# A change to a kernel

A Trainium2 kernel in raw Bass for eight cores. Each change is traced through the code before it is run; then its result is given, and at the end why.

## The inputs

From the reference program:

~~~python
kernel_name = 'mk_recurrent_d1_jaxref_2048_b49f12'
def setup_inputs(seed: int = 0):
    np.random.seed(seed)
    _w = jnp.asarray
    def _L0_attn_setup():
        import jax, jax.numpy as jnp
        import numpy as np
        Q_HEADS = 32
        KV_HEADS = 8
        HEAD_DIM = 64
        D_MODEL = 2048
        BATCH = 1
        SEQ = 2048
        def _alibi_bias(n, g, dtype):
            pos = jnp.arange(n)
            rel = -jnp.abs(pos[None, :] - pos[:, None]).astype(dtype)
            slopes = 2.0 ** (-jnp.arange(g, dtype=dtype) / g)
            return slopes[None, :, None, None, None] * rel[None, None, None]
        key = jax.random.key(seed)
        ks = jax.random.split(key, 6)
        s = 0.02
        return {'hidden_states': jax.random.normal(ks[0], (BATCH, SEQ, D_MODEL), jnp.float32), 'Wq': jax.random.normal(ks[1], (D_MODEL, D_MODEL), jnp.float32) * s, 'bq': jnp.zeros((D_MODEL,), jnp.float32), 'Wk': jax.random.normal(ks[2], (HEAD_DIM * KV_HEADS, D_MODEL), jnp.float32) * s, 'bk': jnp.zeros((HEAD_DIM * KV_HEADS,), jnp.float32), 'Wv': jax.random.normal(ks[3], (HEAD_DIM * KV_HEADS, D_MODEL), jnp.float32) * s, 'bv': jnp.zeros((HEAD_DIM * KV_HEADS,), jnp.float32), 'Wo': jax.random.normal(ks[4], (D_MODEL, D_MODEL), jnp.float32) * s}
    _L0_attn_in = _L0_attn_setup()
    def _L0_ffn_setup():
        import jax, jax.numpy as jnp
        import numpy as np
        from jax import lax
        TOP_K = 2
        NORM_TOPK = True
        W_SCALE = 0.02
        key = jax.random.key(seed)
        k1, k2, k3, k4 = jax.random.split(key, 4)
        B, S, D = (4, 2048, 2048)
        E, H = (8, 1408)
        x = jax.random.normal(k1, (B, S, D), dtype=jnp.float32)
        gate_up_proj = jax.random.normal(k2, (E, 2 * H, D), dtype=jnp.float32) * W_SCALE
        down_proj = jax.random.normal(k3, (E, D, H), dtype=jnp.float32) * W_SCALE
        router_w = jax.random.normal(k4, (E, D), dtype=jnp.float32) * W_SCALE
        return {'x': x, 'gate_up_proj': gate_up_proj, 'down_proj': down_proj, 'router_w': router_w}
    _L0_ffn_in = _L0_ffn_setup()
    _d = {
        "L0_attn_hidden_states": _L0_attn_in["hidden_states"],
        "L0_attn_Wq": _L0_attn_in["Wq"],
        "L0_attn_bq": _L0_attn_in["bq"],
        "L0_attn_Wk": _L0_attn_in["Wk"],
        "L0_attn_bk": _L0_attn_in["bk"],
        "L0_attn_Wv": _L0_attn_in["Wv"],
        "L0_attn_bv": _L0_attn_in["bv"],
        "L0_attn_Wo": _L0_attn_in["Wo"],
        "L0_ffn_gate_up_proj": _L0_ffn_in["gate_up_proj"],
        "L0_ffn_down_proj": _L0_ffn_in["down_proj"],
        "L0_ffn_router_w": _L0_ffn_in["router_w"],
    }
    _x0 = _d["L0_attn_hidden_states"]
    _d["L0_attn_hidden_states"] = jax.random.normal(jax.random.fold_in(jax.random.key(seed), 1), (4, 4096, 2048), dtype=_x0.dtype)
    del _x0
    return _d
~~~

## The kernel

This version passes the check below. Parts that the changes do not touch are left out, as marked.

~~~python
import contextlib
import numpy as np
import concourse.bass as bass
import concourse.mybir as mybir
from concourse.bass_utils import run_bass_kernel_spmd
F32 = mybir.dt.float32
BF16 = mybir.dt.bfloat16
I32 = mybir.dt.int32
AF = mybir.ActivationFunctionType
ALU = mybir.AluOpType
AX = mybir.AxisListType.X
D = 2048
S = 4096
NB = 4
OWN = 2048
NTOK = 2304
NT = NTOK // 128
NG = 4
NE = 8
NH = 1408
EPS = 1e-5
BIGC = 65536.0
SLOPES = [2.0 ** (-g / NG) for g in range(NG)]
WIN = [104, 124, 148, 176]
TABW = 128 + 2 * max(WIN)
NSLOT = 64
NUNIT = 4 * NSLOT
LEAD = 5
LAG = 3
NEB = 4
NBLK = 23
NSUB = 2 * NBLK
C_IDX, C_IDXB, C_KT, C_LT = 0, 128, 256, 320
C_BC = 384
C_OFG = C_BC + NBLK * 8
C_P = C_OFG + 22
C_TOK = C_P + 1
C_TRI = C_TOK + 16
NRC = C_TRI + 128
def unit_of(i):
    s = i // 4
    o = s // 4
    return o, s % 4, i % 4, o // 4, o % 4
def pieces(g, c, u):
    w = WIN[g]
    q0, q1 = max(0, 128 * u - w), min(512, 128 * u + 128 + w)
    out = [(4 * c + u, q0, q1 - q0, 0)]
    rel, e0, e1 = [(-1, 0, w), (-2, 0, w - 128), (5, 640 - w, 512), (4, 512 - w, 512)][u]
    if e1 > e0 and 4 * c + rel >= 0:
        out.append((4 * c + rel, e0, e1 - e0, q1 - q0))
    return out
def pv_parts(g, c, u):
    out, w = [], WIN[g]
    front = min(512, 128 * u + w) if u else 0
    for kb, q0, n, col in pieces(g, c, u):
        cut = min(max(front, q0), q0 + n)
        for a, b in ((q0, cut), (cut, q0 + n)):
            if b > a:
                out.append([kb, a, b - a, col + a - q0, u == 0 and not out, False])
        front = max(front, q0 + n)
    out[-1][5] = u == 3
    return out
def columns(g, c, u):
    return sum(p[2] for p in pieces(g, c, u))
def build_program():
    nc = bass.Bass("TRN2", target_bir_lowering=False)
    X = nc.dram_tensor("X", [NTOK, D], F32, kind="ExternalInput").ap()
    WQ = nc.dram_tensor("WQ", [16, 128, 16, 128], F32, kind="ExternalInput").ap()
    WK = nc.dram_tensor("WK", [4, 128, 16, 128], F32, kind="ExternalInput").ap()
    WV = nc.dram_tensor("WV", [128, 16, 512], F32, kind="ExternalInput").ap()
    WO = nc.dram_tensor("WO", [4, 128, 16, 512], F32, kind="ExternalInput").ap()
    BQ = nc.dram_tensor("BQ", [128, 16], F32, kind="ExternalInput").ap()
    BK = nc.dram_tensor("BK", [128, 4], F32, kind="ExternalInput").ap()
    BV = nc.dram_tensor("BV", [128, 512], F32, kind="ExternalInput").ap()
    GUP = nc.dram_tensor("GUP", [NE * 22 * 128, 2048], F32, kind="ExternalInput").ap()
    DWN = nc.dram_tensor("DWN", [NE * 11 * 128, 2048], F32, kind="ExternalInput").ap()
    RC = nc.dram_tensor("RC", [128, NRC], F32, kind="ExternalInput").ap()
    RTR = nc.dram_tensor("RTR", [128, 16, 8], F32, kind="ExternalInput").ap()
    EYE = nc.dram_tensor("EYE", [128, 128], F32, kind="ExternalInput").ap()
    TAB = nc.dram_tensor("TAB", [NG, 128, 4, TABW], F32, kind="ExternalInput").ap()
    OUT = nc.dram_tensor("OUT", [OWN, D], F32, kind="ExternalOutput").ap()
    XN = nc.dram_tensor("XN", [OWN, D], BF16, kind="Internal").ap()
    TOK = nc.dram_tensor("TOK", [NSUB * 128, 1], I32, kind="Internal").ap()
    YD = nc.dram_tensor("YD", [NSUB * 128, D], F32, kind="Internal").ap()
    SPS = nc.dram_tensor("SPS", [16, 128, D], BF16, kind="Internal").ap()
    es = contextlib.ExitStack()
    with es:
        sem = lambda name: es.enter_context(nc.semaphore(name))
        sems = lambda name, n: [sem(f"{name}{i}") for i in range(n)]
        alloc = lambda st: (lambda name, shape, dt: st.enter_context(nc.sbuf_tensor(name, shape, dt)))
        sConst, sEye, sRtr = sem("sConst"), sem("sEye"), sem("sRtr")
        sX = sems("sX", 3)
        sOne = sem("sOne")
        sVar = sem("sVar")
        sStd = sem("sStd")
# ... lines 96 to 105 left out
        sKs = sem("sKs")
        sKn = sem("sKn")
        sKr = sem("sKr")
        sVc = sem("sVc")
        sWq = sems("sWq", 2)
        sQ = sem("sQ")
        sQe = sem("sQe")
        sQs = sem("sQs")
        sQn = sem("sQn")
        sQr = sem("sQr")
        sNegc = sem("sNegc")
        sTab = sems("sTab", 2)
        sSc = sem("sSc")
        sEx = sem("sEx")
        sMv = sem("sMv")
        sPv = sem("sPv")
        sHs = sem("sHs")
        sLn = sem("sLn")
        sRz = sem("sRz")
        sAo = sem("sAo")
        sWO = sems("sWO", 2)
        sO = sem("sO")
# ... lines 128 to 158 left out
        sSB = sems("sSB", 2)
        sCm = sem("sCm")
        sGb = sem("sGb")
        sOut = sem("sOut")
        sOS = sems("sOS", 2)
        sBar = sem("sBar")
        sbuf = alloc(es)
        eye = sbuf("eye", [128, 128], BF16)
        eyef = sbuf("eyef", [8, 8], F32)
        halfones = sbuf("halfones", [128, 2, 128], BF16)
        bq8 = sbuf("bq8", [128, 16], F32)
        bk_sb = sbuf("bk_sb", [128, 4], F32)
        negc = sbuf("negc", [128, NSLOT], F32)
        hc = sbuf("hc", [128, NSLOT], F32)
        hs = sbuf("hs", [128, NSLOT], F32)
        qm = sbuf("qm", [128, NSLOT, 2], F32)
        kq = sbuf("kq", [128, 4, 5, 2], F32)
        kmx = sbuf("kmx", [128, 4, 2], F32)
        kmh = sbuf("kmh", [128, 4, 2], F32)
        gd = sbuf("gd", [128, 6, 4, 2], F32)
        rtr = sbuf("rtr", [128, 16, 8], BF16)
        L = sbuf("L", [128, 16, 8], F32)
        tokz = sbuf("tokz", [NSUB, 128], I32)
        tokid = sbuf("tokid", [128, 16], I32)
        w12 = sbuf("w12", [128, 2, 16], F32)
        slot_i = sbuf("slot_i", [128, 2, 16], I32)
        toki = sbuf("toki", [128, NSUB], I32)
        ig = sbuf("ig", [128, NBLK, 22], I32)
        idw = sbuf("idw", [128, NBLK, 11], I32)
        pp = [es.enter_context(nc.psum_tensor(f"pp{i}", [128, 2, 512], F32)) for i in range(4)]
        es1 = contextlib.ExitStack()
# ... lines 190 to 192 left out
        wq = sbuf1("wq", [128, 2, 16, 128], BF16)
        sq = sbuf1("sq", [128, 2, 512], BF16)
        es2 = contextlib.ExitStack()
        sbuf2 = alloc(es2)
# ... lines 197 to 219 left out
        eb = sbuf1("eb", [128, NEB, 2, TABW], BF16)
        rz = sbuf1("rz", [128, 512], F32)
# ... lines 222 to 230 left out
        aoT = qT
# ... lines 232 to 255 left out
        bank = lambda i: pp[i // 2][:, i % 2, :]
# ... lines 257 to 260 left out
        chunk_n = lambda g: 128 * len(chunk_tiles[g])
        xt_chunk = lambda g, k: xnT[:, k, g * 512:g * 512 + 512] if g < 4 else nxT[:, k, :]
        def xt_tile(T):
            return xnT[:, :, T * 128:(T + 1) * 128] if T < 16 else nxT[:, :, (T - 16) * 128:(T - 15) * 128]
        def barrier(e, n):
            e.nop().then_inc(sBar, 1)
            e.wait_ge(sBar, 5 * n)
        def sp_program(e):
            def load(T):
                if T >= 3:
                    e.wait_ge(sXn, T - 2)
                e.dma_start(out=xbuf[:, T % 3, :], in_=X[T * 128:(T + 1) * 128, :]).then_inc(sX[T % 3], 16)
# ... lines 273 to 292 left out
            e.dma_start(out=toki[:], in_=TOK.rearrange("(j p) o -> p (j o)", p=128),
                        allow_slow_non_contiguous=True).then_inc(sTi, 16)
            for i in range(64):
                n, m = i // 16, i % 16
# ... lines 297 to 314 left out
        def sp_moe(e):
            for b in range(NBLK):
                for j in range(2):
                    e.wait_ge(sYe, b * 8 + j * 4 + 4)
                    r0 = (2 * b + j) * 128
                    e.dma_start(out=YD[r0:r0 + 128, :], in_=yb[:, j, :]).then_inc(sYs[j], 16)
            e.wait_ge(sYs[0], 16 * NBLK)
            e.wait_ge(sYs[1], 16 * NBLK)
        def sp_out(e, i):
            e.wait_ge(sOut, i + 1)
            e.dma_start(out=OUT[i * 128:(i + 1) * 128, :], in_=outb[:, i % 2, :]).then_inc(sOS[i % 2], 16)
        def pool_program(e):
# ... lines 327 to 334 left out
            e.wait_ge(sVe, NT)
            e.wait_ge(sKr, 20)
            e.wait_ge(sLc, 4)
            e.wait_ge(sXS[0], 96)
# ... lines 339 to 344 left out
            for c in range(2):
                for i in range(16):
                    e.indirect_dma_start(
                        out=TOK, out_offset=bass.IndirectOffsetOnAxis(ap=slot_i[:, c, i:i + 1], axis=0),
                        in_=tokid[:, i:i + 1], in_offset=None).then_inc(sSc2, 16)
            for o in range(2, 16):
                e.wait_ge(sQ, 4 * (o - 1))
                e.dma_start(out=wq[:, o % 2, :, :], in_=WQ[o]).then_inc(sWq[o % 2], 16)
                if o in (7, 11):
                    g = (o + 1) // 4
                    e.wait_ge(sMv, 64 * (g - 1))
                    e.dma_start(out=tab[:, g % 2, :, :], in_=TAB[g]).then_inc(sTab[g % 2], 16)
            e.wait_ge(sQ, NSLOT)
            for n in range(2):
                e.dma_start(out=woT[:, n, :, :], in_=WO[n]).then_inc(sWO[n], 16)
# ... lines 360 to 362 left out
            e.wait_ge(sIdx, 1)
            e.wait_ge(sAo, NSLOT)
            pool_tokens(e, 0)
            pool_gates(e, 0, last_gup)
# ... lines 367 to 382 left out
        def pool_tokens(e, b):
            for j in range(2):
                e.indirect_dma_start(out=xg[:, j, :], out_offset=None, in_=XN,
                                     in_offset=bass.IndirectOffsetOnAxis(ap=toki[:, 2 * b + j:2 * b + j + 1], axis=0)
                                     ).then_inc(sXg, 16)
        def pool_gates(e, b, last_gup):
            for hg in range(11):
                if b:
                    e.wait_ge(sGU, (b - 1) * 11 + hg + 1)
                for hf in range(2):
                    c = 2 * hg + hf
                    e.indirect_dma_start(
                        out=gupw[:, hg, hf * 2048:(hf + 1) * 2048], out_offset=None, in_=GUP,
                        in_offset=bass.IndirectOffsetOnAxis(ap=ig[:, b, c:c + 1], axis=0),
                        bounds_check=last_gup, oob_is_err=False).then_inc(sGW[hg], 16)
        def pool_moe(e, last_gup, last_dwn):
            for b in range(NBLK):
# ... lines 400 to 404 left out
                for k in range(11):
                    if b and k == 0:
                        e.wait_ge(sDn, 8 * b)
                    e.indirect_dma_start(
                        out=dwnw[:, k, :], out_offset=None, in_=DWN,
                        in_offset=bass.IndirectOffsetOnAxis(ap=idw[:, b, k:k + 1], axis=0),
                        bounds_check=last_dwn, oob_is_err=False).then_inc(sDW[k], 16)
        def pe_transpose_tile(e, T):
            e.wait_ge(sXn, T + 1)
            for hf in range(2):
                j = 2 * T + hf
                if j >= 2:
                    e.wait_ge(sTe, j - 1)
                for kk in range(8):
                    k = hf * 8 + kk
                    mm = e.transpose(bankh(j % 2)[:, kk * 128:(kk + 1) * 128],
                                     xnb[:, T % 3, k * 128:(k + 1) * 128], eye[:])
                mm.then_inc(sTp, 1)
        def pe_v(e, T):
            if T == 0:
                e.wait_ge(sWv, 64)
            e.wait_ge(sTe, 2 * T + 2)
            if T >= 2:
                e.wait_ge(sVe, T - 1)
            if T % 4 == 0 and 1 <= T // 4 <= 4:
                e.wait_ge(sLe, T // 4)
            if T % 4 == 1 and 1 <= T // 4 <= 4:
                e.wait_ge(sLc, T // 4)
            xt = xt_tile(T)
            for k in range(16):
                mm = e.matmul(bank(2 + T % 2), xt[:, k, :], wv[:, k, :], start=(k == 0), stop=(k == 15))
            mm.then_inc(sV, 1)
        def pe_k(e, g, m):
            j = 4 * g + m
            if g == 0:
                e.wait_ge(sWk[m], 16)
            if j >= 2:
                e.wait_ge(sKe, j - 1)
            for k in range(16):
                mm = e.matmul(bank(4 + m % 2)[:, 0:chunk_n(g)], wk[:, m, k, :], xt_chunk(g, k),
                              start=(k == 0), stop=(k == 15))
            mm.then_inc(sK, 1)
        def pe_knorm(e, g, m):
            j = 4 * g + m
            e.wait_ge(sKs, j + 1)
            if j:
                e.wait_ge(sKr, j)
            n = chunk_n(g)
            e.matmul(bank(6)[:, 0:n], halfones[:, 0, :], sq[:, j % 2, 0:n], start=True, stop=True)
            e.matmul(bank(7)[:, 0:n], halfones[:, 1, :], sq[:, j % 2, 0:n], start=True, stop=True).then_inc(sKn, 1)
        def pe_logits(e, g):
            e.wait_ge(sVe, 4 * g + 3)
            if g == 0:
                e.wait_ge(sRtr, 16)
            for k in range(16):
                mm = e.matmul(bank(2)[0:8, :], rtr[:, k, :], xnT[:, k, g * 512:(g + 1) * 512],
                              start=(k == 0), stop=(k == 15))
            mm.then_inc(sLg, 1)
        def pe_logits_turn(e, g):
            e.wait_ge(sLe, g + 1)
            e.wait_ge(sVe, 4 * g + 4)
            for i in range(4):
                mm = e.transpose(bank(3)[:, i * 8:(i + 1) * 8], lgf[0:8, i * 128:(i + 1) * 128], eyef[0:8, 0:8])
            mm.then_inc(sLt, 1)
        def pe_ranks(e):
            e.wait_ge(sRm, 1)
            rk = bank(0)[:, 0:128].rearrange("p (i x) -> p i x", i=16)
            e.matmul(rk, trib[:], mskb[:], start=True, stop=False)
            for j in range(15):
                e.matmul(rk[:, j + 1:16, :], oneb[:], mskb[:, j, :].unsqueeze(1).to_broadcast([128, 15 - j, 8]),
                         start=False, stop=(j == 14))
            for i in range(16):
                mm = e.matmul(bank(1)[:, 0:8], oneb[:], mskb[:, i, :], start=(i == 0), stop=(i == 15))
            mm.then_inc(sRk, 1)
        def pe_q(e, s, k0, k1):
            o, c = s // 4, s % 4
            if k0 == 0:
                if c == 0:
                    e.wait_ge(sWq[o % 2], 16 * (o // 2 + 1))
                if s:
                    e.wait_ge(sQr, s)
                else:
                    e.wait_ge(sKr, 20)
            for k in range(k0, k1):
                mm = e.matmul(bank(6), wq[:, o % 2, k, :], xnT[:, k, c * 512:(c + 1) * 512],
                              start=(k == 0), stop=(k == 15))
            if k1 == 16:
                mm.then_inc(sQ, 1)
        def pe_qnorm(e, s):
            e.wait_ge(sQs, s + 1)
            e.matmul(bank(6), halfones[:, 0, :], sq[:, s % 2, :], start=True, stop=True)
            e.matmul(bank(7), halfones[:, 1, :], sq[:, s % 2, :], start=True, stop=True).then_inc(sQn, 1)
        def pe_scores(e, i):
            o, c, u, g, pr = unit_of(i)
            if i >= 2:
                e.wait_ge(sEx, i - 1)
            if u == 0:
                e.wait_ge(sQe, i // 4 + 1)
            for kb, q0, n, col in pieces(g, c, u):
                for hh in range(2):
                    r = slice(64 * hh, 64 * hh + 64)
                    mm = e.matmul(pp[i % 2][:, hh, col:col + n], kT[r, pr, kb * 128:(kb + 1) * 128],
                                  qT[r, o, c * 512 + q0:c * 512 + q0 + n], start=True, stop=True)
            mm.then_inc(sSc, 1)
        def pe_pv(e, i):
            o, c, u, g, pr = unit_of(i)
            e.wait_ge(sMv, i + 1)
            if u == 0 and i:
                e.wait_ge(sAo, i // 4)
            for kb, q0, n, col, first, last in pv_parts(g, c, u):
                for hh in range(2):
                    mm = e.matmul(pp[2][:, hh, q0:q0 + n],
                                  v[:, kb, pr, hh:hh + 2, :].rearrange("p a b -> p (a b)"),
                                  eb[:, i % NEB, hh, col:col + n], start=first, stop=last)
            mm.then_inc(sPv, 1)
        def pe_program(e):
            e.wait_ge(sEye, 16)
            pe_transpose_tile(e, 0)
            e.wait_ge(sOne, 1)
            e.wait_ge(sConst, 64)
            for g in range(5):
                for T in chunk_tiles[g]:
                    if T + 1 < NT:
                        pe_transpose_tile(e, T + 1)
                    pe_v(e, T)
                pe_k(e, g, 0)
                pe_k(e, g, 1)
                pe_knorm(e, g, 0)
                pe_k(e, g, 2)
                pe_knorm(e, g, 1)
                if g < 4:
                    pe_logits(e, g)
                pe_k(e, g, 3)
                pe_knorm(e, g, 2)
                if g < 4:
                    pe_logits_turn(e, g)
                pe_knorm(e, g, 3)
            for s in range(LEAD):
                pe_q(e, s, 0, 16)
                if s == 1:
                    pe_ranks(e)
                if s + 1 < LEAD:
                    pe_qnorm(e, s)
            e.wait_ge(sSlot, 1)
            for i in range(NUNIT + LAG):
                s, u = i // 4, i % 4
                if i < NUNIT:
                    pe_scores(e, i)
                if u == 1 and s + LEAD - 1 < NSLOT:
                    pe_qnorm(e, s + LEAD - 1)
                if s + LEAD < NSLOT:
                    if u == 2:
                        pe_q(e, s + LEAD, 0, 4)
                    if u == 3:
                        pe_q(e, s + LEAD, 4, 16)
                if i >= LAG:
                    pe_pv(e, i - LAG)
            e.wait_ge(sAo, NSLOT)
            for i in range(64):
                n, m = i // 16, i % 16
                if m == 0:
                    e.wait_ge(sWO[n % 2], 16 * (n // 2 + 1))
                if i >= 4:
                    e.wait_ge(sOe, i - 3)
                for t in range(16):
                    mm = e.matmul(bank(i % 4), aoT[:, t, m * 128:(m + 1) * 128], woT[:, n % 2, t, :],
                                  start=(t == 0), stop=(t == 15))
                mm.then_inc(sO, 1)
            barrier(e, 1)
            pe_moe(e)
        def pe_tokens(e, b):
            e.wait_ge(sXg, 32 * (b + 1))
            for q in range(4):
                tb = b * 4 + q
                if tb >= 2:
                    e.wait_ge(sTc, tb - 1)
                for kk in range(4):
                    for j in range(2):
                        k = q * 4 + kk
                        mm = e.transpose(bankh(6 + tb % 2)[:, kk * 256 + j * 128:kk * 256 + j * 128 + 128],
                                         xg[:, j, k * 128:(k + 1) * 128], eye[:])
                mm.then_inc(sTb, 1)
        def pe_moe(e):
            pe_tokens(e, 0)
            for b in range(NBLK):
                e.wait_ge(sTc, 4 * (b + 1))
                for hg in range(11):
# ... lines 592 to 595 left out
                    for k in range(16):
                        e.matmul(bank(gi % 3)[:, 0:256], gupw[:, hg, k * 256:k * 256 + 128], xTb[:, k, :],
                                 start=(k == 0), stop=False)
                        mm = e.matmul(bank(gi % 3)[:, 256:512], gupw[:, hg, k * 256 + 128:k * 256 + 256], xTb[:, k, :],
                                      start=False, stop=(k == 15))
                    mm.then_inc(sGU, 1)
                if b + 1 < NBLK:
                    pe_tokens(e, b + 1)
                e.wait_ge(sHe, 11 * (b + 1))
                for j in range(2):
                    for n in range(4):
# ... lines 607 to 609 left out
                        for k in range(11):
                            if j == 0 and n == 0:
                                e.wait_ge(sDW[k], 16 * (b + 1))
                            mm = e.matmul(bank(3 + d % 3), he[:, k, j * 128:(j + 1) * 128],
                                          dwnw[:, k, n * 512:(n + 1) * 512], start=(k == 0), stop=(k == 10))
                        mm.then_inc(sDn, 1)
        def act_std(e, T):
            e.wait_ge(sVar, T + 1)
            e.activation(stat[:, T, 2:3], stat[:, T, 1:2], AF.Sqrt).then_inc(sStd, 1)
        def act_turned(e, T):
            xt = xt_tile(T)
            for hf in range(2):
                j = 2 * T + hf
                e.wait_ge(sTp, j + 1)
                e.activation(xt[:, hf * 8:hf * 8 + 8, :],
                             bankh(j % 2).rearrange("p (a b) -> p a b", a=8), AF.Identity).then_inc(sTe, 1)
        def act_exp(e, i):
            o, c, u, g, pr = unit_of(i)
            n = columns(g, c, u)
            e.wait_ge(sSc, i + 1)
            if i >= NEB:
                e.wait_ge(sPv, i - NEB + 1)
            if i % 16 == 0:
                e.wait_ge(sNegc, o + 1)
                e.activation(hs[:, 4 * o:4 * o + 4], hc[:, 4 * o:4 * o + 4], AF.Exp).then_inc(sHs, 1)
            e.activation(eb[:, i % NEB, :, 0:n], pp[i % 2][:, :, 0:n], AF.Exp,
                         bias=negc[:, i // 4:i // 4 + 1]).then_inc(sEx, 1)
        def act_recip(e, s):
            e.wait_ge(sPv, 4 * s + 4)
            e.wait_ge(sHs, s // 4 + 1)
            if s:
                e.wait_ge(sAo, s)
            e.activation(rz[0:64, :], pp[2][64:128, 0, :], AF.Ln, scale=hs[64:128, s:s + 1])
            e.activation(rz[64:128, :], pp[2][0:64, 1, :], AF.Ln, scale=hs[0:64, s:s + 1]).then_inc(sLn, 1)
            e.wait_ge(sLn, s + 1)
            e.activation(rz[:], rz[:], AF.Exp, bias=hc[:, s:s + 1], scale=-1.0).then_inc(sRz, 1)
        def act_program(e):
            for T in range(3):
                act_std(e, T)
            act_turned(e, 0)
            e.wait_ge(sConst, 64)
            for g in range(5):
                n = chunk_n(g)
                for T in chunk_tiles[g]:
                    if T + 1 < NT:
                        act_turned(e, T + 1)
                    if T + 3 < NT:
                        act_std(e, T + 3)
                for m in range(4):
                    j = 4 * g + m
                    kd = kT[:, m, g * 512:g * 512 + n]
                    e.wait_ge(sK, j + 1)
                    e.activation(kd, bank(4 + m % 2)[:, 0:n], AF.Identity, bias=bk_sb[:, m:m + 1]).then_inc(sKe, 1)
                    e.wait_ge(sKe, j + 1)
                    if j >= 2:
                        e.wait_ge(sKn, j - 1)
                    e.activation(sq[:, j % 2, 0:n], kd, AF.Square).then_inc(sKs, 1)
            e.wait_ge(sGp, 1)
            e.activation(w12[:, 0, :], rv[:, 6, :], AF.Sigmoid).then_inc(sSg, 1)
            for i in range(NUNIT + LAG):
                s, u = i // 4, i % 4
                if i < NUNIT:
                    act_exp(e, i)
                if u == 2 and s:
                    act_recip(e, s - 1)
            for i in range(64):
                e.wait_ge(sO, i + 1)
                if i >= 8:
                    e.wait_ge(sSm[i % 8], 16 * (i // 8))
                e.activation(sm[:, i % 8, :], bank(i % 4), AF.Identity).then_inc(sOe, 1)
            barrier(e, 1)
            for b in range(NBLK):
                for hg in range(11):
                    gi = b * 11 + hg
                    e.wait_ge(sGU, gi + 1)
                    if gi >= 2:
                        e.wait_ge(sHe, gi - 1)
                    e.activation(silu_t[:, gi % 2, :], bank(gi % 3)[:, 0:256], AF.Silu).then_inc(sSi, 1)
                for j in range(2):
                    for n in range(4):
                        d = b * 8 + j * 4 + n
                        e.wait_ge(sDn, d + 1)
                        if b and n == 0:
                            e.wait_ge(sYs[j], 16 * b)
                        e.activation(yb[:, j, n * 512:(n + 1) * 512], bank(3 + d % 3), AF.Identity).then_inc(sYe, 1)
            for i in range(16):
                e.wait_ge(sCm, i + 1)
                e.activation(gbuf[:, i % 2, :], gbuf[:, i % 2, :], AF.Silu).then_inc(sGb, 1)
        chain = [0]
        def link(e, ins):
            ins.then_inc(sVc, 1)
            chain[0] += 1
            e.wait_ge(sVc, chain[0])
        def dve_stats(e, T):
            e.wait_ge(sX[T % 3], 16 * (T // 3 + 1))
            for i in range(4):
                bn = e.bn_stats(st6[:, T % 2, i, :], xbuf[:, T % 3, i * 512:(i + 1) * 512])
            link(e, bn)
            link(e, e.bn_aggr(stat[:, T, 0:2], st6[:, T % 2].rearrange("p a b -> p (a b)")))
            e.tensor_scalar(stat[:, T, 1:2], stat[:, T, 1:2], EPS, None, ALU.add).then_inc(sVar, 1)
        def dve_norm(e, T):
            e.wait_ge(sStd, T + 1)
            link(e, e.reciprocal(stat[:, T, 3:4], stat[:, T, 2:3]))
            link(e, e.scalar_tensor_tensor(stat[:, T, 4:5], stat[:, T, 0:1], -1.0, stat[:, T, 3:4],
                                           ALU.mult, ALU.mult))
            if T >= 3:
                e.wait_ge(sTp, 2 * (T - 2))
                e.wait_ge(sXS[T % 3], 16 * (T // 3))
            e.tensor_scalar(xnb[:, T % 3, :], xbuf[:, T % 3, :], stat[:, T, 3:4], stat[:, T, 4:5],
                            ALU.mult, ALU.add).then_inc(sXn, 1)
        def dve_v(e, T):
            e.wait_ge(sV, T + 1)
            e.tensor_tensor(v[:, T, :, 0:3:2, :], bank(2 + T % 2).rearrange("p (a c b) -> p a c b", a=4, c=2),
                            bvb[:].rearrange("p (a c b) -> p a c b", a=4, c=2), ALU.add).then_inc(sVe, 1)
        def dve_kmax(e, g, m):
            e.wait_ge(sKn, 4 * g + m + 1)
            e.tensor_reduce(kq[:, m, g, :], pp[3][:, :, 0:chunk_n(g)], axis=AX, op=ALU.max).then_inc(sKr, 1)
        def dve_q(e, s):
            o, c = s // 4, s % 4
            dst = qT[:, o, c * 512:(c + 1) * 512]
            e.wait_ge(sQ, s + 1)
            if s == 0:
                e.wait_ge(sOne, 2)
                e.wait_ge(sXS[0], 96)
                e.wait_ge(sXS[1], 80)
                e.wait_ge(sXS[2], 80)
            e.tensor_scalar(dst, bank(6), 0.125, bq8[:, o:o + 1], ALU.mult, ALU.add).then_inc(sQe, 1)
            e.wait_ge(sQe, s + 1)
            if s >= 2:
                e.wait_ge(sQn, s - 1)
            else:
                e.wait_ge(sKn, 20)
            e.tensor_tensor(sq[:, s % 2, :], dst, dst, ALU.mult).then_inc(sQs, 1)
        def dve_qmax(e, s):
            e.wait_ge(sQn, s + 1)
            e.tensor_reduce(qm[:, s, :], pp[3][:], axis=AX, op=ALU.max).then_inc(sQr, 1)
            if s % 4 == 3:
                e.wait_ge(sQr, s + 1)
                dve_guard(e, s // 4)
        def dve_guard(e, o):
            pr = o % 4
            qv = qm[:, 4 * o:4 * o + 4, :]
            km = kmx[:, pr, :].unsqueeze(1).to_broadcast([128, 4, 2])
            kh = kmh[:, pr, :].unsqueeze(1).to_broadcast([128, 4, 2])
            G = lambda i: gd[:, i, :, :]
            e.tensor_tensor(G(0), qv, km, ALU.mult)
            link(e, e.scalar_tensor_tensor(G(1), qv, 4.0, kh, ALU.mult, ALU.add))
            link(e, e.reciprocal(G(2), G(1)))
            link(e, e.tensor_tensor(G(3), G(0), G(2), ALU.mult))
            link(e, e.tensor_tensor(G(4), G(1), G(3), ALU.add))
            link(e, e.reciprocal(G(2), G(4)))
            link(e, e.tensor_tensor(G(3), G(0), G(2), ALU.mult))
            link(e, e.scalar_tensor_tensor(G(5), G(4), 0.25, G(3), ALU.mult, ALU.add))
            link(e, e.tensor_reduce(gd[:, 1, :, 0:1].rearrange("p a o -> p (a o)"), G(5), axis=AX, op=ALU.max))
            e.tensor_scalar(hc[:, 4 * o:4 * o + 4], gd[:, 1, :, 0:1].rearrange("p a o -> p (a o)"), 0.5, None,
                            ALU.mult)
            e.tensor_scalar(negc[:, 4 * o:4 * o + 4], gd[:, 1, :, 0:1].rearrange("p a o -> p (a o)"), -1.0, None,
                            ALU.mult).then_inc(sNegc, 1)
        def dve_mult(e, i):
            o, c, u, g, pr = unit_of(i)
            n = columns(g, c, u)
            if i % 64 == 0:
                e.wait_ge(sTab[g % 2], 16 * (g // 2 + 1))
            e.wait_ge(sEx, i + 1)
            e.tensor_tensor(eb[:, i % NEB, :, 0:n], eb[:, i % NEB, :, 0:n],
                            tab[:, g % 2, u, 0:n].unsqueeze(1).to_broadcast([128, 2, n]), ALU.mult).then_inc(sMv, 1)
        def dve_finish(e, s):
            o, c = s // 4, s % 4
            cols = slice(c * 512, (c + 1) * 512)
            e.wait_ge(sRz, s + 1)
            e.tensor_tensor(aoT[0:64, o, cols], pp[2][0:64, 0, :], rz[0:64, :], ALU.mult)
            e.tensor_tensor(aoT[64:128, o, cols], pp[2][64:128, 1, :], rz[64:128, :],
                            ALU.mult).then_inc(sAo, 1)
        def bc(ap2):
            return ap2.unsqueeze(2).to_broadcast([128, 16, 8])
        def dve_choices(e):
            idx, idxb = rc3(C_IDX), rc3(C_IDXB)
            e.wait_ge(sRC, 16)
            e.memset(oneb[:], 1.0)
            e.tensor_copy(tokid[:], rc[:, C_TOK:C_TOK + 16])
            e.tensor_copy(trib[:], rc[:, C_TRI:C_TRI + 128])
            e.wait_ge(sLc, 4)
            link(e, e.tensor_reduce(rv[:, 0, :], L[:], axis=AX, op=ALU.max))
            link(e, e.tensor_tensor(ra[:], L[:], bc(rv[:, 0, :]), ALU.is_equal))
            link(e, e.scalar_tensor_tensor(rb[:], ra[:], -BIGC, idxb, ALU.mult, ALU.add))
            link(e, e.tensor_reduce(rv[:, 1, :], rb[:], axis=AX, op=ALU.min))
            link(e, e.tensor_tensor(oh1[:], idx, bc(rv[:, 1, :]), ALU.is_equal))
            link(e, e.scalar_tensor_tensor(rb[:], oh1[:], -BIGC, L[:], ALU.mult, ALU.add))
            link(e, e.tensor_reduce(rv[:, 2, :], rb[:], axis=AX, op=ALU.max))
            link(e, e.tensor_tensor(ra[:], rb[:], bc(rv[:, 2, :]), ALU.is_equal))
            link(e, e.scalar_tensor_tensor(rb[:], ra[:], -BIGC, idxb, ALU.mult, ALU.add))
            link(e, e.tensor_reduce(rv[:, 3, :], rb[:], axis=AX, op=ALU.min))
            link(e, e.tensor_tensor(oh2[:], idx, bc(rv[:, 3, :]), ALU.is_equal))
            e.tensor_tensor(mskb[:], oh1[:], oh2[:], ALU.add).then_inc(sRm, 1)
            e.tensor_tensor(rv[:, 6, :], rv[:, 0, :], rv[:, 2, :], ALU.subtract).then_inc(sGp, 1)
        def dve_slots(e):
            e.wait_ge(sRk, 1)
            link(e, e.tensor_copy(nbs[:, 0, :], bank(1)[:, 0:8]))
            link(e, e.tensor_tensor(nbx[:], nbs[:, 0, :].unsqueeze(2).to_broadcast([128, 8, 8]), rc8(C_KT), ALU.is_ge))
            link(e, e.tensor_reduce(nbs[:, 1, :], nbx[:], axis=AX, op=ALU.add))
# ... lines 810 to 831 left out
            e.tensor_tensor(idw[:], beb[:, 3, :].unsqueeze(2).to_broadcast([128, NBLK, 11]),
                            rc[:, C_OFG:C_OFG + 11].unsqueeze(1).to_broadcast([128, NBLK, 11]), ALU.add).then_inc(sIdx, 1)
            e.wait_ge(sSg, 1)
            link(e, e.tensor_scalar(w12[:, 1, :], w12[:, 0, :], -1.0, 1.0, ALU.mult, ALU.add))
        def dve_moe(e):
            for b in range(NBLK):
                if b == 0:
                    dve_tokens(e, 0)
                for hg in range(11):
                    gi = b * 11 + hg
                    e.wait_ge(sSi, gi + 1)
                    e.tensor_tensor(he[:, hg, :], silu_t[:, gi % 2, :], bank(gi % 3)[:, 256:512],
                                    ALU.mult).then_inc(sHe, 1)
                if b + 1 < NBLK:
                    dve_tokens(e, b + 1)
        def dve_tokens(e, b):
            for q in range(4):
                tb = b * 4 + q
                e.wait_ge(sTb, tb + 1)
                e.tensor_copy(xTb[:, q * 4:q * 4 + 4, :].rearrange("p a b -> p (a b)"),
                              bankh(6 + tb % 2)).then_inc(sTc, 1)
        def dve_join(e, i):
            e.wait_ge(sY1[i % 2], 16 * (i // 2 + 1))
            if i >= 2:
                e.wait_ge(sOut, i - 1)
            link(e, e.tensor_scalar(gbuf[:, i % 2, :], y1[:, i % 2, :], w12[:, 0, i:i + 1], None, ALU.mult))
            e.wait_ge(sY2[i % 2], 16 * (i // 2 + 1))
            e.scalar_tensor_tensor(gbuf[:, i % 2, :], y2[:, i % 2, :], w12[:, 1, i:i + 1], gbuf[:, i % 2, :],
                                   ALU.mult, ALU.add).then_inc(sCm, 1)
        def dve_finish_rows(e, i):
            e.wait_ge(sXL[i % 2], 16 * (i // 2 + 1))
            e.wait_ge(sSB[i % 2], 16 * (i // 2 + 1))
            e.wait_ge(sGb, i + 1)
            link(e, e.tensor_tensor(gbuf[:, i % 2, :], gbuf[:, i % 2, :], sob[:, i % 2, :], ALU.mult))
            e.tensor_tensor(outb[:, i % 2, :], outb[:, i % 2, :], gbuf[:, i % 2, :], ALU.add).then_inc(sOut, 1)
        def dve_program(e):
            chain[0] = 0
            e.memset(tokz[:], 0).then_inc(sTz0, 1)
            e.memset(halfones[:], 0.0)
            link(e, e.memset(v[:, :, :, 1, :], 1.0))
            e.memset(halfones[0:64, 0, :], 1.0)
            e.memset(halfones[64:128, 1, :], 1.0).then_inc(sOne, 1)
            for T in range(3):
                dve_stats(e, T)
            dve_norm(e, 0)
            dve_norm(e, 1)
            e.wait_ge(sConst, 64)
            e.tensor_scalar(bq8[:], bq8[:], 0.125, None, ALU.mult).then_inc(sOne, 1)
            for g in range(5):
                for T in chunk_tiles[g]:
                    if T + 3 < NT:
# ... lines 883 to 888 left out
                if g < 4:
                    e.wait_ge(sLg, g + 1)
                    e.tensor_copy(lgf[:], bank(2)[0:8, :]).then_inc(sLe, 1)
                dve_kmax(e, g, 2)
                if g < 4:
                    e.wait_ge(sLt, g + 1)
                    e.tensor_copy(L[:, g * 4:g * 4 + 4, :],
                                  bank(3)[:, 0:32].rearrange("p (i x) -> p i x", i=4)).then_inc(sLc, 1)
                dve_kmax(e, g, 3)
            e.wait_ge(sKr, 20)
            link(e, e.tensor_reduce(kmx[:], kq[:].rearrange("p m g h -> p m h g"), axis=AX, op=ALU.max))
            link(e, e.tensor_scalar(kmh[:], kmx[:], 0.0625, 1e-20, ALU.mult, ALU.add))
            dve_choices(e)
            dve_q(e, 0)
            dve_qmax(e, 0)
            dve_slots(e)
            for s in range(1, LEAD - 1):
                dve_q(e, s)
                dve_qmax(e, s)
            for i in range(NUNIT + LAG):
                s, u = i // 4, i % 4
                if u == 0 and s + LEAD - 1 < NSLOT:
                    dve_q(e, s + LEAD - 1)
                if u == 1 and s + LEAD - 1 < NSLOT:
                    dve_qmax(e, s + LEAD - 1)
                if i < NUNIT:
                    dve_mult(e, i)
                if u == 2 and s:
                    dve_finish(e, s - 1)
            barrier(e, 1)
            dve_moe(e)
            dve_join(e, 0)
            for i in range(16):
                if i + 1 < 16:
                    dve_join(e, i + 1)
                dve_finish_rows(e, i)
        block = es.enter_context(nc.Block())
        block.sync(sp_program)
        block.gpsimd(pool_program)
        block.tensor(pe_program)
        block.scalar(act_program)
        block.vector(dve_program)
    return nc
_CACHE = {}
def router_constants():
    p = np.arange(128, dtype=np.float32)[:, None]
    row = lambda a: np.broadcast_to(np.asarray(a, np.float32).reshape(1, -1), (128, np.size(a)))
    e8 = np.arange(8)
    return np.ascontiguousarray(np.concatenate([
        row(np.tile(e8, 16)), row(np.tile(e8, 16) + BIGC),
        row(np.tile(np.arange(8) * 256 + 0.5, 8)), row(e8[None, :] < e8[:, None]),
        row(np.repeat(np.arange(NBLK), 8)), row(np.arange(22) * 128), p,
        np.arange(16, dtype=np.float32)[None, :] * 128 + p,
        (p < np.arange(128, dtype=np.float32)[None, :]).astype(np.float32)], axis=1).astype(np.float32))
def _packs(inp):
    f32 = np.float32
# ... lines 945 to 959 left out
    for o in range(16):
        g, pr = o // 4, o % 4
        A = 8 * pr + g
# ... lines 963 to 987 left out
    return dict(RC=router_constants(), WQ=WQp, WK=WKp, WV=WVp, WO=WOp, BQ=BQp, BK=BKp, BV=BVp,
                GUP=GUPp, DWN=DWNp, RTR=RTRp, EYE=EYEp, TAB=TABp)
def make_in_maps(inp):
    x = np.asarray(inp["L0_attn_hidden_states"], np.float32)
    shared = _packs(inp)
    in_maps = []
    for c in range(8):
        b, h = c // 2, c % 2
        m = dict(shared)
        m["X"] = np.ascontiguousarray(x[b, :NTOK] if h == 0 else x[b, ::-1][:NTOK])
        in_maps.append(m)
    return in_maps
def kernel(**inp):
    if "nc" not in _CACHE:
        _CACHE["nc"] = build_program()
    nc = _CACHE["nc"]
    in_maps = make_in_maps(inp)
    res = run_bass_kernel_spmd(nc, in_maps, core_ids=list(range(8)))
    out = np.empty((NB, S, D), np.float32)
    for c in range(8):
        b, h = c // 2, c % 2
        got = res.results[c]["OUT"]
        out[b, h * OWN:(h + 1) * OWN] = got if h == 0 else got[::-1]
    return out
~~~

## The check

Each version is built for the chip and then run in the instruction-level simulator with its race detector on. The run must end, and the outputs must be finite and agree with the reference within bounds. A version can fail by a data race, a semaphore race, a deadlock, NaN or inf, wrong values, a read of memory that it has not written, or a refusal by the build. The simulator fills memory that was never written with NaN and refuses most reads of bytes that still belong to an earlier tile.

## Change 1, to the kernel above

~~~diff
--- before.py
+++ after.py
@@ -25,7 +25,7 @@
 TABW = 128 + 2 * max(WIN)
 NSLOT = 64
 NUNIT = 4 * NSLOT
-LEAD = 5
+LEAD = 6
 LAG = 3
 NEB = 4
 NBLK = 23
@@ -113,6 +113,8 @@
         sQs = sem("sQs")
         sQn = sem("sQn")
         sQr = sem("sQr")
+        sKb = sem("sKb")
+        sQb = sem("sQb")
         sNegc = sem("sNegc")
         sTab = sems("sTab", 2)
         sSc = sem("sSc")
@@ -165,17 +167,19 @@
         sbuf = alloc(es)
         eye = sbuf("eye", [128, 128], BF16)
         eyef = sbuf("eyef", [8, 8], F32)
-        halfones = sbuf("halfones", [128, 2, 128], BF16)
+        halfones = sbuf("halfones", [128, 128], BF16)
+        onesf = sbuf("onesf", [128, 128], F32)
         bq8 = sbuf("bq8", [128, 16], F32)
         bk_sb = sbuf("bk_sb", [128, 4], F32)
         negc = sbuf("negc", [128, NSLOT], F32)
         hc = sbuf("hc", [128, NSLOT], F32)
         hs = sbuf("hs", [128, NSLOT], F32)
-        qm = sbuf("qm", [128, NSLOT, 2], F32)
-        kq = sbuf("kq", [128, 4, 5, 2], F32)
-        kmx = sbuf("kmx", [128, 4, 2], F32)
-        kmh = sbuf("kmh", [128, 4, 2], F32)
-        gd = sbuf("gd", [128, 6, 4, 2], F32)
+        qm = sbuf("qm", [128, NSLOT], F32)
+        kq = sbuf("kq", [128, 4, 5], F32)
+        km1 = sbuf("km1", [128, 4], F32)
+        kmx = sbuf("kmx", [128, 2, 4], F32)
+        kmh = sbuf("kmh", [128, 2, 4], F32)
+        gd = sbuf("gd", [128, 6, 2, 4], F32)
         rtr = sbuf("rtr", [128, 16, 8], BF16)
         L = sbuf("L", [128, 16, 8], F32)
         tokz = sbuf("tokz", [NSUB, 128], I32)
@@ -450,8 +454,10 @@
             if j:
                 e.wait_ge(sKr, j)
             n = chunk_n(g)
-            e.matmul(bank(6)[:, 0:n], halfones[:, 0, :], sq[:, j % 2, 0:n], start=True, stop=True)
-            e.matmul(bank(7)[:, 0:n], halfones[:, 1, :], sq[:, j % 2, 0:n], start=True, stop=True).then_inc(sKn, 1)
+            e.matmul(bank(7)[:, 0:n], halfones[:], sq[:, j % 2, 0:n], start=True, stop=True).then_inc(sKn, 1)
+        def pe_spread(e, src):
+            e.matmul(bank(7)[:, 0:4], onesf[0:1, :], src[0:1, :], start=True, stop=False)
+            return e.matmul(bank(7)[:, 4:8], onesf[64:65, :], src[64:65, :], start=False, stop=True)
         def pe_logits(e, g):
             e.wait_ge(sVe, 4 * g + 3)
             if g == 0:
@@ -482,9 +488,7 @@
                 if c == 0:
                     e.wait_ge(sWq[o % 2], 16 * (o // 2 + 1))
                 if s:
-                    e.wait_ge(sQr, s)
-                else:
-                    e.wait_ge(sKr, 20)
+                    e.wait_ge(sQe, s)
             for k in range(k0, k1):
                 mm = e.matmul(bank(6), wq[:, o % 2, k, :], xnT[:, k, c * 512:(c + 1) * 512],
                               start=(k == 0), stop=(k == 15))
@@ -492,8 +496,16 @@
                 mm.then_inc(sQ, 1)
         def pe_qnorm(e, s):
             e.wait_ge(sQs, s + 1)
-            e.matmul(bank(6), halfones[:, 0, :], sq[:, s % 2, :], start=True, stop=True)
-            e.matmul(bank(7), halfones[:, 1, :], sq[:, s % 2, :], start=True, stop=True).then_inc(sQn, 1)
+            if s == 0:
+                e.wait_ge(sOne, 3)
+            elif s % 4 == 0:
+                e.wait_ge(sNegc, s // 4)
+            else:
+                e.wait_ge(sQr, s)
+            e.matmul(bank(7), halfones[:], sq[:, s % 2, :], start=True, stop=True).then_inc(sQn, 1)
+        def pe_bound(e, o):
+            e.wait_ge(sQr, 4 * o + 4)
+            pe_spread(e, qm[:, 4 * o:4 * o + 4]).then_inc(sQb, 1)
         def pe_scores(e, i):
             o, c, u, g, pr = unit_of(i)
             if i >= 2:
@@ -513,8 +525,10 @@
                 e.wait_ge(sAo, i // 4)
             for kb, q0, n, col, first, last in pv_parts(g, c, u):
                 for hh in range(2):
-                    mm = e.matmul(pp[2][:, hh, q0:q0 + n],
-                                  v[:, kb, pr, hh:hh + 2, :].rearrange("p a b -> p (a b)"),
+                    e.matmul(pp[2][64 * hh:64 * hh + 64, 0, q0:q0 + n], v[:, kb, pr, 2 * hh, :],
+                             eb[:, i % NEB, hh, col:col + n], start=first, stop=last)
+                for hh in range(2):
+                    mm = e.matmul(pp[2][64 * hh:64 * hh + 64, 1, q0:q0 + n], v[:, kb, pr, 1, :],
                                   eb[:, i % NEB, hh, col:col + n], start=first, stop=last)
             mm.then_inc(sPv, 1)
         def pe_program(e):
@@ -539,12 +553,16 @@
                 if g < 4:
                     pe_logits_turn(e, g)
                 pe_knorm(e, g, 3)
+            e.wait_ge(sKr, 21)
+            pe_spread(e, km1[:]).then_inc(sKb, 1)
             for s in range(LEAD):
                 pe_q(e, s, 0, 16)
                 if s == 1:
                     pe_ranks(e)
-                if s + 1 < LEAD:
-                    pe_qnorm(e, s)
+                if s:
+                    pe_qnorm(e, s - 1)
+                if s == 4:
+                    pe_bound(e, 0)
             e.wait_ge(sSlot, 1)
             for i in range(NUNIT + LAG):
                 s, u = i // 4, i % 4
@@ -552,6 +570,8 @@
                     pe_scores(e, i)
                 if u == 1 and s + LEAD - 1 < NSLOT:
                     pe_qnorm(e, s + LEAD - 1)
+                if u == 2 and s % 4 == 2 and s + LEAD - 1 < NSLOT:
+                    pe_bound(e, (s + LEAD - 1) // 4)
                 if s + LEAD < NSLOT:
                     if u == 2:
                         pe_q(e, s + LEAD, 0, 4)
@@ -639,8 +659,7 @@
             e.wait_ge(sHs, s // 4 + 1)
             if s:
                 e.wait_ge(sAo, s)
-            e.activation(rz[0:64, :], pp[2][64:128, 0, :], AF.Ln, scale=hs[64:128, s:s + 1])
-            e.activation(rz[64:128, :], pp[2][0:64, 1, :], AF.Ln, scale=hs[0:64, s:s + 1]).then_inc(sLn, 1)
+            e.activation(rz[:], pp[2][:, 1, :], AF.Ln, scale=hs[:, s:s + 1]).then_inc(sLn, 1)
             e.wait_ge(sLn, s + 1)
             e.activation(rz[:], rz[:], AF.Exp, bias=hc[:, s:s + 1], scale=-1.0).then_inc(sRz, 1)
         def act_program(e):
@@ -723,7 +742,7 @@
                             bvb[:].rearrange("p (a c b) -> p a c b", a=4, c=2), ALU.add).then_inc(sVe, 1)
         def dve_kmax(e, g, m):
             e.wait_ge(sKn, 4 * g + m + 1)
-            e.tensor_reduce(kq[:, m, g, :], pp[3][:, :, 0:chunk_n(g)], axis=AX, op=ALU.max).then_inc(sKr, 1)
+            e.tensor_reduce(kq[:, m, g:g + 1], bank(7)[:, 0:chunk_n(g)], axis=AX, op=ALU.max).then_inc(sKr, 1)
         def dve_q(e, s):
             o, c = s // 4, s % 4
             dst = qT[:, o, c * 512:(c + 1) * 512]
@@ -742,15 +761,13 @@
             e.tensor_tensor(sq[:, s % 2, :], dst, dst, ALU.mult).then_inc(sQs, 1)
         def dve_qmax(e, s):
             e.wait_ge(sQn, s + 1)
-            e.tensor_reduce(qm[:, s, :], pp[3][:], axis=AX, op=ALU.max).then_inc(sQr, 1)
-            if s % 4 == 3:
-                e.wait_ge(sQr, s + 1)
-                dve_guard(e, s // 4)
+            e.tensor_reduce(qm[:, s:s + 1], bank(7), axis=AX, op=ALU.max).then_inc(sQr, 1)
         def dve_guard(e, o):
             pr = o % 4
-            qv = qm[:, 4 * o:4 * o + 4, :]
-            km = kmx[:, pr, :].unsqueeze(1).to_broadcast([128, 4, 2])
-            kh = kmh[:, pr, :].unsqueeze(1).to_broadcast([128, 4, 2])
+            e.wait_ge(sQb, o + 1)
+            qv = bank(7)[:, 0:8].rearrange("p (h c) -> p h c", h=2)
+            km = kmx[:, :, pr:pr + 1].to_broadcast([128, 2, 4])
+            kh = kmh[:, :, pr:pr + 1].to_broadcast([128, 2, 4])
             G = lambda i: gd[:, i, :, :]
             e.tensor_tensor(G(0), qv, km, ALU.mult)
             link(e, e.scalar_tensor_tensor(G(1), qv, 4.0, kh, ALU.mult, ALU.add))
@@ -760,11 +777,9 @@
             link(e, e.reciprocal(G(2), G(4)))
             link(e, e.tensor_tensor(G(3), G(0), G(2), ALU.mult))
             link(e, e.scalar_tensor_tensor(G(5), G(4), 0.25, G(3), ALU.mult, ALU.add))
-            link(e, e.tensor_reduce(gd[:, 1, :, 0:1].rearrange("p a o -> p (a o)"), G(5), axis=AX, op=ALU.max))
-            e.tensor_scalar(hc[:, 4 * o:4 * o + 4], gd[:, 1, :, 0:1].rearrange("p a o -> p (a o)"), 0.5, None,
-                            ALU.mult)
-            e.tensor_scalar(negc[:, 4 * o:4 * o + 4], gd[:, 1, :, 0:1].rearrange("p a o -> p (a o)"), -1.0, None,
-                            ALU.mult).then_inc(sNegc, 1)
+            link(e, e.tensor_tensor(gd[:, 1, 0, :], gd[:, 5, 0, :], gd[:, 5, 1, :], ALU.max))
+            e.tensor_scalar(hc[:, 4 * o:4 * o + 4], gd[:, 1, 0, :], 0.5, None, ALU.mult)
+            e.tensor_scalar(negc[:, 4 * o:4 * o + 4], gd[:, 1, 0, :], -1.0, None, ALU.mult).then_inc(sNegc, 1)
         def dve_mult(e, i):
             o, c, u, g, pr = unit_of(i)
             n = columns(g, c, u)
@@ -777,9 +792,7 @@
             o, c = s // 4, s % 4
             cols = slice(c * 512, (c + 1) * 512)
             e.wait_ge(sRz, s + 1)
-            e.tensor_tensor(aoT[0:64, o, cols], pp[2][0:64, 0, :], rz[0:64, :], ALU.mult)
-            e.tensor_tensor(aoT[64:128, o, cols], pp[2][64:128, 1, :], rz[64:128, :],
-                            ALU.mult).then_inc(sAo, 1)
+            e.tensor_tensor(aoT[:, o, cols], pp[2][:, 0, :], rz[:], ALU.mult).then_inc(sAo, 1)
         def bc(ap2):
             return ap2.unsqueeze(2).to_broadcast([128, 16, 8])
         def dve_choices(e):
@@ -869,8 +882,9 @@
             e.memset(tokz[:], 0).then_inc(sTz0, 1)
             e.memset(halfones[:], 0.0)
             link(e, e.memset(v[:, :, :, 1, :], 1.0))
-            e.memset(halfones[0:64, 0, :], 1.0)
-            e.memset(halfones[64:128, 1, :], 1.0).then_inc(sOne, 1)
+            e.memset(onesf[:], 1.0)
+            e.memset(halfones[0:64, 0:64], 1.0)
+            e.memset(halfones[64:128, 64:128], 1.0).then_inc(sOne, 1)
             for T in range(3):
                 dve_stats(e, T)
             dve_norm(e, 0)
@@ -896,8 +910,10 @@
                                   bank(3)[:, 0:32].rearrange("p (i x) -> p i x", i=4)).then_inc(sLc, 1)
                 dve_kmax(e, g, 3)
             e.wait_ge(sKr, 20)
-            link(e, e.tensor_reduce(kmx[:], kq[:].rearrange("p m g h -> p m h g"), axis=AX, op=ALU.max))
-            link(e, e.tensor_scalar(kmh[:], kmx[:], 0.0625, 1e-20, ALU.mult, ALU.add))
+            e.tensor_reduce(km1[:], kq[:], axis=AX, op=ALU.max).then_inc(sKr, 1)
+            e.wait_ge(sKb, 1)
+            link(e, e.tensor_copy(kmx[:], bank(7)[:, 0:8].rearrange("p (h c) -> p h c", h=2)))
+            e.tensor_scalar(kmh[:], kmx[:], 0.0625, 1e-20, ALU.mult, ALU.add).then_inc(sOne, 1)
             dve_choices(e)
             dve_q(e, 0)
             dve_qmax(e, 0)
@@ -905,6 +921,8 @@
             for s in range(1, LEAD - 1):
                 dve_q(e, s)
                 dve_qmax(e, s)
+                if s == 3:
+                    dve_guard(e, 0)
             for i in range(NUNIT + LAG):
                 s, u = i // 4, i % 4
                 if u == 0 and s + LEAD - 1 < NSLOT:
@@ -915,6 +933,8 @@
                     dve_mult(e, i)
                 if u == 2 and s:
                     dve_finish(e, s - 1)
+                if u == 3 and s % 4 == 2 and s + LEAD - 1 < NSLOT:
+                    dve_guard(e, (s + LEAD - 1) // 4)
             barrier(e, 1)
             dve_moe(e)
             dve_join(e, 0)
~~~

### Trace

1. Inventory, in diff order.
- `LEAD` 5 to 6.
- New semaphores `sKb`, `sQb`.
- `halfones` becomes one [128,128] block; `onesf` F32 and `km1` are new; `qm`, `kq`, `kmx`, `kmh`, `gd` are reshaped.
- `pe_knorm`, `pe_qnorm`: one matmul, bank 7.
- `pe_spread`: two one-row F32 matmuls into bank 7, columns 0:4 and 4:8.
- `pe_q` (bank 6) waits on `sQe`, not `sQr`.
- `pe_bound` is new.
- `pe_pv`: values in bank 4, sums in bank 5, 64-partition halves.
- PE prologue and loop reordered.
- `act_recip`, `dve_finish`: one full-height instruction each.
- `dve_kmax`, `dve_qmax`, `dve_guard` read bank 7; guard is called separately.
- Memsets of `onesf` and the two diagonal blocks; `sKr` reaches 21, `sOne` 3.

2. Space: `onesf` adds 512 B per partition, `km1` 16; `halfones` gives back 256, `qm` 256, `kq` 80. The total shrinks.

3. `onesf` and `halfones` writers: both memsets precede the one that raises `sOne` to 1, on VectorE, whose queue is strict FIFO by the Trainium skill (PSUM page). `pe_spread` also follows `sKr` 21, raised much later. The block diagonal sums rows 0..63 into outputs 0..63 and the rest into 64..127, so row 0 stands for one head and row 64 for the other, as `pe_spread` reads them.

4. K maxima: `kq[:, m, g:g+1]` is filled for 20 pairs, `km1` reduces [128,4,5] after `sKr` 20 and makes 21. PE waits 21, spreads, raises `sKb`; DVE copies bank 7 to `kmx` [128,2,4] under a link, then `kmh` raises `sOne` to 3. Is `kmh` complete before `dve_guard(0)`, with its link gone? Guard waits `sQb` 1, from `pe_bound(0)`, behind `pe_qnorm(0)`, which waits `sOne` 3. Ordered. All three `sOne` increments come from DVE in order, so `sOne` 2 in `dve_q(0)` still means bq8.

5. Prologue deadlock? PE: spread, q0, q1 (waits `sQe` 1), ranks, norm0 (`sQs` 1, `sOne` 3), q2, norm1, q3, norm2, q4, norm3, bound0 (`sQr` 4), q5 (`sQe` 5), norm4 (`sNegc` 1). DVE: choices, q0, qmax0 (`sQn` 1), slots (`sRk` 1, already issued), q1, qmax1, q2, qmax2, q3, qmax3, guard0 (`sQb` 1), q4, qmax4. q1 on PE needs only `dve_q(0)`; ranks need only choices; norm4 needs guard0, which needs bound0 ahead of it. No cycle.

6. Loop, first trips. DVE i=0 runs `dve_q(5)`: `sQ` 6 from the prologue, `sq[1]` free by `sQn` 4. PE i=1: `pe_qnorm(5)` needs `sQs` 6 and `sQr` 5. PE i=2: `pe_q(6,0,4)` needs `sQe` 6. DVE i=4: `dve_q(6)` needs `sQ` 7, issued at PE i=3. These agree.

7. Guard trip, s=2. PE i=9 norm7; DVE i=9 qmax7 gives `sQr` 8; PE i=10 bound(1); DVE i=11 guard(1) after mult 11. mult 11 needs exp 11, which needs `sPv` 8 from pv(7), issued after bound(1) at PE i=10; bound(1) needs only DVE i=9. PE i=13 norm8 waits `sNegc` 2 from DVE i=11, and exp 16 waits the same. Last: s=58 gives bound and guard 15, slot 63; guards 1..15 come from s=2,6,...,58. No hang.

8. Bank 7 reuse: a norm with s%4 != 0 waits `sQr` s, so the previous maximum was read. After a bound, the next norm has s%4 == 0 and waits `sNegc`, raised after both guard reads of bank 7. Before the barrier, bank 6 is read only by `dve_q` before `sQe`. The cross-engine accesses are fenced.

9. `wq` prefetch with the longer lead: slot 32 is computed at s=26. Pool's load of o=8 sits behind o=7's `sMv` 64, met by mult 63. Slot 48 at s=42 is behind `sMv` 128, met at i=127. Both arrive earlier than needed.

10. `pe_pv`: `v[:, kb, pr, 2*hh, :]` takes indices 0 and 2, the values; index 1 is ones. Outputs are [64,n] at partitions 0 and 64 of banks 4 and 5. Do the two `start=True` matmuls in one bank wipe each other? The Trainium skill (PSUM) gives the clear as bank x written quadrants: 0-1 for hh=0, 2-3 for hh=1, disjoint. These are column tiles with K=128, which that page allows in one bank together. For u=0 the single first part is the only starter; later new columns meet cleared bits and overwrite.

11. `act_recip` then scales bank 5 by `hs` on all 128 rows, the same value per column slot, and `dve_finish` multiplies bank 4 rows by matching `rz` rows. `sAo` still guards the next start.

12. `dve_guard` operands: one PSUM input each, [128,2,4] broadcasts of `kmx[:, :, pr:pr+1]`; the `ALU.max` of the two halves replaces the reduce. `gd[:, 1, 0, :]` is rewritten after G(1)'s linked last reader. Legal and ordered.

13. `pe_spread` itself: `onesf[0:1, :]`, `src[0:1, :]`, `start=True` into `bank(7)[:, 0:4]`, then `onesf[64:65, :]`, `src[64:65, :]`, `start=False` into `bank(7)[:, 4:8]`. Bits: the first clears all four quadrants, sets columns 0:4; the second finds 4:8 clear and overwrites. Values are right if the two run apart. Are they apart? The row position comes from the operands' start partition: 0 for the first, 64 for the second, so K=1 lands in different row tiles. Both write all 128 partitions of bank 7. Nothing stands between them: no wait, and only the second carries an increment. The Trainium skill (TensorE tiling) has matmuls of different row tiles run concurrently, starting about 4 ns apart, and its PSUM page says different row tiles must not access one bank at the same time, that software must separate them, and that the collision was raised at 4 or more fp32 columns, exactly this width. In-order start and finish does not separate them. By contrast `pe_scores` sends its row tiles 0 and 64 to separate banks `pp[i % 2][:, hh, ...]`. The suspicion stays open: it occurs for `km1` first, then for each of 16 bounds.

14. Weighing: counts, waits, bits, shapes and space close. The one remaining fault is the pair of row tiles writing bank 7 unseparated, first met at the `km1` spread before any query work. Whether the detector models TensorE against itself is the uncertainty; if it does not, values come out right. The forecast is a PSUM bank conflict, with a pass as the near alternative.

Verdict before the run: it fails with a data race (chance of passing: 42 in 100).

### Result

The version failed with a data race.

~~~text
PsumBankConflict: PSUM bank conflict (core 0): PE WRITE(pp3) and the earlier PE WRITE(pp3) both use PSUM bank 7, partitions 0-31, and nothing orders them: the earlier instruction is PE instruction #997 and engine PE is only synchronized with PE instructions through #996. PSUM collision: two Tensor Engine matmuls from different row tiles (stationary operands at SBUF partitions 0 and 64, tiling mode 32x128) write the same PSUM bank quadrant (partitions 0-127 and 0-127) without ordering. The PE array runs different row tiles of one tiling mode concurrently; on trn2 this is NRT error 1004 (PSUM_COLLISION) at 4 or more fp32 columns per matmul and silently wrong sums at 1-2 columns.
Prior Instruction I-2974 :  PE Matmult out=[dt.float32@pp3_set+512:[[1024, 128], [1, 4]]] in=[dt.float32@km1_set:[[4, 1], [1, 4]], dt.float32@onesf_set:[[128, 1], [1, 128]]] start_tensor_calc=True stop_tensor_calc=False tile_size=(32, 128) tile_position=(0, 0) 
Current Instruction I-2975 :  PE Matmult out=[dt.float32@pp3_set+516:[[1024, 128], [1, 4]]] in=[dt.float32@km1_set+256:[[4, 1], [1, 4]], dt.float32@onesf_set+8192:[[128, 1], [1, 128]]] start_tensor_calc=False stop_tensor_calc=True tile_size=(32, 128) tile_position=(64, 0)  update:S[sKb]++1
Prior Instruction Traceback:
  File 
~~~

## Trying a fix

Step 13 found this. PE #997 is the km1 matmul at row tile 0, writing pp3+512; I-2975 at row tile 64 writes pp3+516, also bank 7. PE must wait for #997's completion between them. Mending pe_spread covers the 16 qm spreads too.

~~~diff
--- before.py
+++ after.py
@@ -456,6 +456,7 @@
             n = chunk_n(g)
             e.matmul(bank(7)[:, 0:n], halfones[:], sq[:, j % 2, 0:n], start=True, stop=True).then_inc(sKn, 1)
-        def pe_spread(e, src):
-            e.matmul(bank(7)[:, 0:4], onesf[0:1, :], src[0:1, :], start=True, stop=False)
+        def pe_spread(e, src, done, n):
+            e.matmul(bank(7)[:, 0:4], onesf[0:1, :], src[0:1, :], start=True, stop=False).then_inc(done, 1)
+            e.wait_ge(done, n)
             return e.matmul(bank(7)[:, 4:8], onesf[64:65, :], src[64:65, :], start=False, stop=True)
         def pe_logits(e, g):
@@ -506,5 +507,5 @@
         def pe_bound(e, o):
             e.wait_ge(sQr, 4 * o + 4)
-            pe_spread(e, qm[:, 4 * o:4 * o + 4]).then_inc(sQb, 1)
+            pe_spread(e, qm[:, 4 * o:4 * o + 4], sQb, 2 * o + 1).then_inc(sQb, 1)
         def pe_scores(e, i):
             o, c, u, g, pr = unit_of(i)
@@ -555,5 +556,5 @@
                 pe_knorm(e, g, 3)
             e.wait_ge(sKr, 21)
-            pe_spread(e, km1[:]).then_inc(sKb, 1)
+            pe_spread(e, km1[:], sKb, 1).then_inc(sKb, 1)
             for s in range(LEAD):
                 pe_q(e, s, 0, 16)
@@ -765,5 +766,5 @@
         def dve_guard(e, o):
             pr = o % 4
-            e.wait_ge(sQb, o + 1)
+            e.wait_ge(sQb, 2 * o + 2)
             qv = bank(7)[:, 0:8].rearrange("p (h c) -> p h c", h=2)
             km = kmx[:, :, pr:pr + 1].to_broadcast([128, 2, 4])
@@ -912,5 +913,5 @@
             e.wait_ge(sKr, 20)
             e.tensor_reduce(km1[:], kq[:], axis=AX, op=ALU.max).then_inc(sKr, 1)
-            e.wait_ge(sKb, 1)
+            e.wait_ge(sKb, 2)
             link(e, e.tensor_copy(kmx[:], bank(7)[:, 0:8].rearrange("p (h c) -> p h c", h=2)))
             e.tensor_scalar(kmh[:], kmx[:], 0.0625, 1e-20, ALU.mult, ALU.add).then_inc(sOne, 1)
~~~

The first matmul now raises sKb or sQb on completion and PE waits for that count before the second row tile starts. Counts are 1 then 2 for sKb, 2o+1 then 2o+2 for sQb, and VectorE waits for the even one. No SBUF or semaphore is added, and PE waits only on its own earlier matmul, so no cycle arises. What remains is a later fault that this early stop hid, perhaps in the column tiles of pe_pv. Chance of passing: 85 in 100.

The patched version passed the check.

The pass confirms that PE's own wait on the first matmul's count orders the pair. VectorE's wait for 2 on `sKb` or 2o+2 on `sQb` orders its read after the second matmul. The patched version was not run on a chip. The patch cures the fault for `km1` and the 16 `qm` spreads. The printed code shows no other place to mend: `pe_scores` keeps row tiles 0 and 64 in separate banks.

## Why change 1 failed

The rule comes from the Trainium skill (PSUM): matmuls of different row tiles may not write one bank at the same time, the hardware does not separate them, and disjoint columns do not help. The message names the conflict by bank and 32-partition quadrant. The change's `pe_spread` issues two one-row matmuls with operands at partitions 0 and 64. Both write all 128 partitions of bank 7, and no wait stands between them. Before the change the norm matmuls contracted all 128 rows, so they shared one row tile, and they wrote banks 6 and 7.

The fault is not only a rule of the simulator: the skill reports error 1004 measured on trn2 at four or more fp32 columns per matmul.

The trace in hindsight. Step 13 decided it, and the message confirms that the pair is first met at `km1`. The result settles step 14's doubt whether the detector checks TensorE against itself.

The deciding steps for the rest hold on recount: step 7, where exp 11 waits `sPv` 11 - 4 + 1 = 8, step 6's counts and step 10's disjoint quadrants. The patched version keeps the split `pe_pv` and the reordered waits, and its pass bears out steps 5 to 8 and step 10 in the simulator only.

To carry over. When a change adds short-contraction matmuls whose operands start at different 32-row groups, check that no two of them in one tiling mode write the same 32-partition quadrant of one PSUM bank, unless a wait for the earlier one's completion or an explicit drain separates them; disjoint columns of one bank are not enough.
